# A change to a kernel

A Trainium2 kernel in raw Bass. Each change is traced through the code before it is run; then its result is given, and at the end why.

## The inputs

From the reference program:

~~~python
kernel_name = 'mk_seq_preln_d2_jaxref_r8_b31a83'
~~~

The reference program's inputs, by name, type and shape:

~~~text
L0_attn_x: float32 [16, 256, 128]
L0_attn_Wqkv: float32 [128, 384]
L0_attn_bqkv: float32 [384]
L0_attn_Wout: float32 [128, 128]
L0_attn_bout: float32 [128]
L0_ffn_wf: float32 [128, 128]
L0_ffn_uf: float32 [128, 128]
L0_ffn_bf: float32 [128]
L0_ffn_wi: float32 [128, 128]
L0_ffn_ui: float32 [128, 128]
L0_ffn_bi: float32 [128]
L0_ffn_wc: float32 [128, 128]
L0_ffn_uc: float32 [128, 128]
L0_ffn_bc: float32 [128]
L0_ffn_wo: float32 [128, 128]
L0_ffn_uo: float32 [128, 128]
L0_ffn_bo: float32 [128]
L0_ffn_in_c: float32 [128]
L1_attn_w_qkv: float32 [384, 128]
L1_attn_w_out: float32 [128, 128]
L1_ffn_Wr: float32 [128, 16]
L1_ffn_br: float32 [16]
L1_ffn_W1: float32 [16, 128, 256]
L1_ffn_b1: float32 [16, 256]
L1_ffn_W2: float32 [16, 256, 128]
L1_ffn_b2: float32 [16, 128]
~~~

## The kernel

This version passes the check below. Parts that the changes do not touch are left out, as marked.

~~~python
from contextlib import ExitStack
import concourse.bass as bass
from concourse import mybir
F32 = mybir.dt.float32
BF16 = mybir.dt.bfloat16
I32 = mybir.dt.int32
U32 = mybir.dt.uint32
ALU = mybir.AluOpType
ACT = mybir.ActivationFunctionType
AX = mybir.AxisListType
P = 128
B = 16
S = 256
D = 128
H = 16
HD = D // H
TT = S // P
# ... lines 18 to 39 left out
        self.sem = ctx.enter_context(nc.semaphore(name))
        self.per = per
    def at(self, b, part=None):
        value = b * self.per + (self.per if part is None else part)
        assert not isinstance(value, int) or value > 0
        return value
    def due(self, b, part=None):
        value = b * self.per + (self.per if part is None else part)
        return not isinstance(value, int) or value > 0
# ... lines 49 to 52 left out
def inverse_root(t, pool, var, root, mark, b):
    y, v = root[:, 0, :], root[:, 1, :]
    steady(pool, t)
    pool.tensor_scalar(v, var, 1.0 / D, EPS, ALU.mult, ALU.add).then_inc(mark.sem, 1)
    pool.wait_ge(mark.sem, mark.at(b, 1))
    pool.tensor_tensor(y, v, t["power"][:, 0:TT], ALU.pow).then_inc(mark.sem, 1)
def normalized_by_vector(dve, X, mv, root, dst, mark, norm, b):
    dve.wait_ge(mark.sem, mark.at(b))
    for i in range(TT):
        dve.tensor_scalar(dst[:, i, :], X[:, 2 * b + i, :], mv[:, i, 1:2], root[:, 0, i:i + 1], ALU.subtract, ALU.mult).then_inc(norm.sem, 1)
# ... lines 63 to 95 left out
def attention_and_recurrence(nc, ctx, t, out_dbg=None):
# ... lines 97 to 100 left out
    with ExitStack() as scope:
# ... lines 102 to 189 left out
        def active(n, lag):
            return not isinstance(n, int) or 0 <= n - lag < B
        def at(n, first):
            return isinstance(n, int) and n == first
# ... lines 194 to 266 left out
        def _(pool):
            identity(pool, t)
            def setup():
                pool.memset(zeros[:, :], 0.0).then_inc(setup_done.sem, 1)
                pool.wait_ge(w_in.sem, w_in.at(0))
                pool.tensor_scalar(gates_uh[:, :, :], gates_u[:, :, :], 0.5, None, ALU.mult).then_inc(setup_done.sem, 1)
                pool.tensor_scalar(gates_bh[:, :], gates_b[:, :], 0.5, None, ALU.mult).then_inc(setup_done.sem, 1)
                pool.wait_ge(setup_done.sem, 3)
                pool.tensor_scalar(state[:, :], zeros[:, :], c_start[:, 0:1], 2.0, ALU.add, ALU.mult)\
                    .then_inc(setup_done.sem, 1)
            def layer_norm(b, mv, root, dst, rt, nm):
                wide = lambda m: m.rearrange("p (i o) -> p i o", o=1).broadcast_to([P, TT, D])
                pool.wait_ge(rt.sem, rt.at(b))
                steady(pool, t)
                pool.tensor_tensor(dst[:, :, :], X[:, bass.ds(2 * b, 2), :], wide(mv[:, :, 1]), ALU.subtract).then_inc(nm.sem, 1)
                pool.wait_ge(nm.sem, nm.at(b, 1))
                pool.tensor_tensor(dst[:, :, :], dst[:, :, :], wide(root[:, 0, :]), ALU.mult).then_inc(nm.sem, 1)
# ... lines 284 to 300 left out
            def iteration(n, r):
# ... lines 302 to 330 left out
                if at(n, -2):
                    pool.wait_ge(qk_w_in.sem, qk_w_in.at(0))
                    pool.tensor_scalar(bqk_s[:, :], bqk[:, :], SCALE, None, ALU.mult).then_inc(bias_set.sem, 1)
# ... lines 334 to 338 left out
                if active(n, 2):
# ... lines 340 to 345 left out
                    pool.tensor_tensor(xb[q][:, :, :], X[:, bass.ds(2 * b, 2), :],
                                       bo[:, :].rearrange("p (o d) -> p o d", o=1).broadcast_to([P, TT, D]), ALU.add)\
# ... lines 348 to 358 left out
        def _(dve):
# ... lines 360 to 381 left out
            def step_carried(b):
# ... lines 383 to 386 left out
                dve.scalar_tensor_tensor(out=carried[:, :, :], in0=gate[:, :, :], scalar=1.0, in1=carry[:, :, :], op0=ALU.add, op1=ALU.mult)\
                    .then_inc(cell.sem, 1)
            def step_state(b):
                dve.wait_ge(cell.sem, cell.at(b, 1))
                dve.scalar_tensor_tensor(out=state[:, :], in0=carried[:, 0, :], scalar=0.5, in1=carried[:, 1, :], op0=ALU.mult, op1=ALU.add)\
                    .then_inc(cell.sem, 1)
            def quotient(b):
# ... lines 394 to 399 left out
                dve.tensor_tensor(on[:, :, :].rearrange("p i (h d) -> p i h d", d=HD), heads[:, :, :, 0:HD],
                                  rz[:, :, :].rearrange("p i (h o) -> p i h o", o=1).broadcast_to([P, TT, H, HD]), ALU.mult)\
                    .then_inc(on_s.sem, 1)
            def iteration(n, r):
# ... lines 404 to 408 left out
                for s in range(8):
# ... lines 410 to 423 left out
                    if s == 0 and at(n, 2):
                        dve.wait_ge(bo_p.sem, bo_p.at(0))
                        dve.tensor_tensor(bo[:, :], p_out[:, 0:D], bo[:, :], ALU.add).then_inc(bo_set.sem, 1)
# ... lines 427 to 442 left out
                    if s == 6 and active(n, 3):
# ... lines 444 to 446 left out
                        dve.tensor_tensor(X[:, bass.ds(2 * b, 2), :], p_tok[:, 0:S].rearrange("p (i d) -> p i d", i=TT), xb[r][:, :, :], ALU.add)\
# ... lines 448 to 788 left out
E = 16
HID = 256
TOP = 2
# ... lines 792 to 794 left out
MOST_TILES = (TOP * TOKENS + E * (P - 1)) // P
ROW = D + 2
NOWHERE = 4 * TOKENS
PAIR = 2
STORED = 3
# ... lines 800 to 814 left out
assert (EARLY_OF * S * TOP - E * (P - 1)) // P >= EARLY
EXPERT = HID + 2 + 2 * D
EXPERT_ROW = EXPERT + D // 2
def linear_attention_and_routing(nc, ctx, t):
    def sig(name, per=1):
        return Signal(nc, ctx, name, per)
    with ExitStack() as scope:
# ... lines 822 to 833 left out
        roots = tmp("roots", [P, B + 3, 3, 2 * TT])
# ... lines 835 to 840 left out
        ex, rl = tmp("ex", [P, TT, 2 * D]), tmp("rl", [P, TT, 2 * D])
        feat = [tmp(f"feat_{r}", [P, TT, 2 * D]) for r in range(PAIR)]
# ... lines 843 to 845 left out
        pay = [tmp(f"pay_{r}", [P, TOP, TT, ROW]) for r in range(STORED)]
        xn4T = tmp("xn4T", [P, S])
        ids = tmp("ids", [P, B, TOP, TT], I32)
        logits, odds, z = tmp("logits", [P, TT, E]), tmp("odds", [P, TOP, TT]), tmp("z", [P, TT])
        best = tmp("best", [P, TT, 8])
        where = tmp("where", [P, TT, 8], U32)
        hot = [tmp(f"hot_{r}", [P, TT, TOP, E]) for r in range(PAIR)]
        sel = [tmp(f"sel_{r}", [P, 2 + TT, E], BF16) for r in range(PAIR)]
        place, mine = [tmp(f"place_{r}", [P, TT + 1, E]) for r in range(PAIR)], tmp("mine", [P, TT, TOP, E])
        pos = [tmp(f"pos_{r}", [P, TT, TOP], U32) for r in range(STORED)]
        counts = place[(B - 1) % PAIR][:, TT, :]
# ... lines 857 to 863 left out
        v3_s, t_s, rot_s, el_s, feat_s = sig("v3_s"), sig("t_s", 3), sig("rot_s"), sig("el_s", 2), sig("feat_s")
        kv_p, kv_s, qfT_p, qfT_s, o_p = sig("kv_p"), sig("kv_s"), sig("qfT_p"), sig("qfT_s"), sig("o_p")
        o_s, onT3_p, onT3_s, u_p, x3_s = sig("o_s", 2), sig("onT3_p"), sig("onT3_s"), sig("u_p"), sig("x3_s")
        st4, nm4, mv_set = sig("st4"), sig("nm4", 2), sig("mv_set")
        x4T_p, x4T_s, lg_p, lg_s, odds_s = sig("x4T_p"), sig("x4T_s"), sig("lg_p"), sig("lg_s"), sig("odds_s", TT)
        top_s, hot_s, pay_s = sig("top_s", 4), sig("hot_s"), sig("pay_s", 2)
        rank_p, pos_s = sig("rank_p"), sig("pos_s", 4)
        sent = [sig(f"sent{q}", 16 * TT * TOP) for q in range(STORED)]
        t["pos_s"], t["sent"], t["rank_p"], t["nm4"] = pos_s, sent, rank_p, nm4
# ... lines 873 to 889 left out
        def active(n, lag):
            return not isinstance(n, int) or 0 <= n - lag < B
        def at(n, first):
            return isinstance(n, int) and n == first
# ... lines 894 to 910 left out
        def count_tiles(then, dve, of, more, least):
            then(dve.tensor_tensor(full[:, :], of, w["region"][:, :], ALU.subtract))
            then(dve.tensor_scalar(counti[:, :], full[:, :], more, least, ALU.add, ALU.max))
            then(dve.tensor_scalar(counti[:, :], counti[:, :], 7, None, ALU.logical_shift_right))
            then(dve.tensor_copy(tiles[0][:, lead:], counti[:, :]))
        def add_up(then, dve):
            for j, s in enumerate((1, 2, 4, 8)):
                a, b = tiles[j % 2], tiles[(j + 1) % 2]
                then(dve.tensor_tensor(b[:, lead:], a[:, lead:], a[:, lead - s:lead - s + E], ALU.add))
        def place_tiles(then, dve, at, step):
            if step == 0:
                then(dve.tensor_scalar(passed[:, 1:], tiles[0][:, lead:], w["iota_t"][:, 0:1], None, ALU.is_le))
            if step == 1:
                then(dve.tensor_reduce(at[:, 0:1], passed[:, 1:], AX.X, ALU.add))
            if step == 2:
                then(dve.tensor_tensor(which[:, :], passed[:, 0:E], passed[:, 1:], ALU.subtract))
            if step == 3:
                then(dve.tensor_tensor(which[:, :], which[:, :], offset[:, :], ALU.mult))
            if step == 4:
                then(dve.tensor_reduce(prevt[:, :], which[:, :], AX.X, ALU.add))
            if step == 5:
                then(dve.scalar_tensor_tensor(out=at[:, 1:2], in0=at[:, 0:1], scalar=float(STRIDE), in1=prevt[:, :], op0=ALU.mult, op1=ALU.add))
            if step == 6:
                then(dve.tensor_scalar(at[:, 1:2], at[:, 1:2], w["iota_t"][:, 0:1], float(E * STRIDE), ALU.add, ALU.min))
            if step == 7:
                then(dve.tensor_scalar(at[:, 0:1], at[:, 0:1], float(E - 1), None, ALU.min))
        def pack_table(dve, i, n):
# ... lines 938 to 941 left out
            for j, (ahead, n_tiles) in enumerate(((1, n + 2), (2, n))):
                dve.wait_ge(mark, 2 + j)
                dve.scalar_tensor_tensor(out=tf[:, 0, 0:n_tiles], in0=tf[:, 0, ahead:n_tiles + ahead], scalar=float(E ** ahead),
                                         in1=tf[:, 0, 0:n_tiles], op0=ALU.mult, op1=ALU.add).then_inc(mark, 1)
            dve.scalar_tensor_tensor(out=tf[:, 1, 0:n], in0=tf[:, 1, 1:n + 1], scalar=float(1 << PLACE_BITS),
                                     in1=tf[:, 1, 0:n], op0=ALU.mult, op1=ALU.add).then_inc(mark, 1)
            dve.wait_ge(mark, 5)
            dve.tensor_copy(tablei[:, :, i * EARLY:i * EARLY + n], tf[:, :, 0:n]).then_inc(table.sem, 1)
        def plan_early(dve, then, n, site):
            step = (n - EARLY_OF - 5) * SITES + site
            if step == 0:
                dve.wait_ge(pos_s.sem, pos_s.at(EARLY_OF - 1, 1))
                dve.wait_ge(zeros_set.sem, zeros_set.at(0))
                then(dve.tensor_tensor(full[:, :], place[(EARLY_OF - 1) % PAIR][:, TT, :], w["region"][:, :], ALU.subtract))
            if step == 1:
                then(dve.tensor_scalar(counti[:, :], full[:, :], 0.0, 0.0, ALU.add, ALU.max))
# ... lines 958 to 961 left out
            if 4 <= step < 8:
                a, b, s = tiles[step % 2], tiles[(step + 1) % 2], 1 << step - 4
                then(dve.tensor_tensor(b[:, lead:], a[:, lead:], a[:, lead - s:lead - s + E], ALU.add))
            if step == 8:
                then(dve.tensor_scalar(capped[:, :], tiles[0][:, lead - 1:], float(EARLY), None, ALU.min))
            if step == 9:
                then(dve.tensor_scalar(offset[:, :], tiles[0][:, lead - 1:lead - 1 + E], -1.0, None, ALU.mult))
# ... lines 969 to 972 left out
        def plan_rest(dve, then, half):
            if half == 0:
                dve.wait_ge(pos_s.sem, pos_s.at(B - 1, 1))
# ... lines 976 to 978 left out
            if half == 1:
                then(dve.tensor_tensor(offset[:, :], taken[:, :], tiles[0][:, lead - 1:lead - 1 + E], ALU.subtract))
                for step in range(8):
                    place_tiles(then, dve, here[1], step)
        def rest_planner(dve):
            then = stepper(dve, plan)
            return lambda half: plan_rest(dve, then, half)
        def rest_turned(pe):
            pe.wait_ge(plan.sem, plan.at(0, PLAN_STEPS))
            pe.wait_ge(row_s[0].sem, row_s[0].at(0, 2))
            table_turned(pe, 1, TILES - EARLY)
        def table_turned(pe, i, n):
            for j in range(2):
                pe.transpose(p_h[0:1, j * n:(j + 1) * n], here[i][0:n, j:j + 1], ident[0:n, 0:n]).then_inc(table_p[i].sem, 1)
        def banks_free(pe):
            pe.wait_ge(x3T_s.sem, x3T_s.at(B - 1))
            pe.wait_ge(qfT_s.sem, qfT_s.at(B - 1))
            pe.wait_ge(onT3_s.sem, onT3_s.at(B - 1))
            pe.wait_ge(x4T_s.sem, x4T_s.at(B - 1))
            pe.wait_ge(rot_s.sem, rot_s.at(B - 1))
            pe.wait_ge(v3_s.sem, v3_s.at(B - 1))
            pe.wait_ge(kv_s.sem, kv_s.at(B - 1))
            pe.wait_ge(o_s.sem, o_s.at(B - 1))
            pe.wait_ge(x3_s.sem, x3_s.at(B - 1))
            pe.wait_ge(pos_s.sem, pos_s.at(B - 1, 1))
        def sums_free(dve):
            dve.wait_ge(x3_s.sem, x3_s.at(B - 1))
        then = experts(nc, ctx, scope, t, ([p_ta, p_tb], [p_qkv[:, 0:512], p_qkv[:, 512:1024]], [p_kvo, p_u, p_h, p_r]),
                       dict(pe=banks_free, dve=sums_free, rest=rest_planner, pack=pack_table, rest_turned=rest_turned))
        block = scope.enter_context(nc.Block())
        @block.sync
        def _(sp):
            sp.dma_start(w["b_all"][:, :], t["b2_dram"][0]).then_inc(w["biases_in"].sem, 16)
            for dst, src in t["w3_loads"]:
                sp.dma_start(dst, src).then_inc(w["loaded3"].sem, 16)
            sp.wait_ge(fill_set.sem, fill_set.at(0))
            sp.dma_start(disp[E * REGION:E * REGION + P, :], w["fill"][:, 0, :]).then_inc(w["loaded3"].sem, 16)
            sp.wait_ge(bsplit.sem, bsplit.at(0))
            for i in range(PARTS):
                sp.dma_start(w["bp"][i:i + 1, :, :].bitcast(BF16), bparts[:, i, :]).then_inc(w["loaded3"].sem, 16)
            blanks = disp[0:E * REGION, :].rearrange("(e r) d -> e r d", e=E)
            for c in range(N_BLANK):
                n = BLANK if c + 1 < N_BLANK else 1
                if c >= BLANKS:
                    sp.wait_ge(blank[c % BLANKS].sem, blank[c % BLANKS].at(c // BLANKS - 1))
                sp.dma_start(blanks[:, c * BLANK * P:(c * BLANK + n) * P, :].rearrange("e (p n) d -> p e (n d)", n=n),
                             w["fill"][:, 0:n, :].rearrange("p (o n) d -> p o (n d)", o=1).broadcast_to([P, E, n * ROW]))\
                    .then_inc(blank[c % BLANKS].sem, 16)
            then["sp"](sp)
        @block.gpsimd
        def _(pool):
            pool.wait_ge(w["loaded"].sem, w["loaded"].at(0))
            for r in range(PAIR):
                pool.memset(KVones[r][:, :, D:D + H], 1.0).then_inc(s2.sem, 1)
            pool.iota(ids[:, :, :, :], pattern=[[TOP * TT, B], [1, TOP], [TOP, TT]], base=0, channel_multiplier=TOP * TT * B,
                      allow_small_or_imprecise_dtypes=True).then_inc(s2.sem, 1)
            for i in range(2):
                pool.memset(tiles[i][:, 0:E // 2], 0.0).then_inc(zeros_set.sem, 1)
            pool.memset(passed[:, 0:1], 1.0).then_inc(zeros_set.sem, 1)
            pool.memset(w["fill"][:, :, 0:D + 1], 0.0).then_inc(fill_set.sem, 1)
            pool.memset(w["fill"][:, :, D + 1:ROW].bitcast(I32), NOWHERE).then_inc(fill_set.sem, 1)
            pool.memset(w["bp"][:, :, :], 0.0).then_inc(bsplit.sem, 1)
            pool.wait_ge(w["biases_in"].sem, w["biases_in"].at(0))
            pool.tensor_copy(bparts[:, 0, :], w["b_all"][:, :]).then_inc(bsplit.sem, 1)
            pool.wait_ge(bsplit.sem, bsplit.at(0, 2))
            pool.tensor_tensor(brest[:, :], w["b_all"][:, :], bparts[:, 0, :], ALU.subtract).then_inc(bsplit.sem, 1)
            pool.wait_ge(bsplit.sem, bsplit.at(0, 3))
            pool.tensor_copy(bparts[:, 1, :], brest[:, :]).then_inc(bsplit.sem, 1)
            pool.wait_ge(bsplit.sem, bsplit.at(0, 4))
            pool.tensor_tensor(brest[:, :], brest[:, :], bparts[:, 1, :], ALU.subtract).then_inc(bsplit.sem, 1)
            pool.wait_ge(bsplit.sem, bsplit.at(0, 5))
            pool.tensor_copy(bparts[:, 2, :], brest[:, :]).then_inc(bsplit.sem, 1)
            def scatter(b, i, k):
                q = b % STORED
                pool.indirect_dma_start(out=disp, out_offset=bass.IndirectOffsetOnAxis(ap=pos[q][:, i, k:k + 1], axis=0),
                                        in_=pay[q][:, k, i, :], in_offset=None).then_inc(sent[q].sem, 16)
            def root_power(m, q):
                if not (active(m, 0) or active(m, 3)):
                    return
                pool.wait_ge(var_s.sem, var_s.at(m))
# ... lines 1059 to 1065 stand in the diff
                        c = b * S // (BLANK * P)
                        pool.wait_ge(blank[c % BLANKS].sem, blank[c % BLANKS].at(c // BLANKS))
                    pool.wait_ge(pos_s.sem, pos_s.at(b))
                    pool.wait_ge(ids_up.sem, ids_up.at(b))
# ... lines 1070 to 1075 stand in the diff
        def _(dve):
            def root_shift(m):
                if not (active(m, 0) or active(m, 3)):
                    return
                dve.wait_ge(power_s.sem, power_s.at(m))
                dve.scalar_tensor_tensor(out=root[m][:, 1, :], in0=mv[m % PAIR][:, :, 1], scalar=-1.0, in1=root[m][:, 0, :],
                                         op0=ALU.mult, op1=ALU.mult).then_inc(shift_s.sem, 1)
            def wide(ap, shape):
                return ap.broadcast_to(shape)
            early_step, early_ready = spaced(dve, early)
            def site(n, s):
                if 0 <= (n - EARLY_OF - 5) * SITES + s < EARLY_STEPS:
                    early_ready()
                    plan_early(dve, early_step, n, s)
            def iteration(n, r):
                outs = p_kvo[:, :].rearrange("p (i c) -> p i c", i=TT)
                if at(n, 0):
                    dve.wait_ge(w["loaded"].sem, w["loaded"].at(0))
                    dve.tensor_scalar(uoh[:, :], w["uo"][:, :], 0.5, None, ALU.mult).then_inc(mv_set.sem, 1)
                    for q in range(PAIR):
# ... lines 1096 to 1110 stand in the diff
                    dve.wait_ge(pos_s.sem, pos_s.at(b, 3))
                    with nc.allow_low_precision(reason="one term of each sum is not zero, and it is a whole number"):
                        dve.tensor_reduce(pos[b % STORED][:, :, :], mine[:, :, :, :], AX.X, ALU.add).then_inc(pos_s.sem, 1)
                if active(n, 2):
                    b = n - 2
                    dve.wait_ge(qkv_p.sem, qkv_p.at(b))
                    if rot_s.due(b - 1):
                        dve.wait_ge(rot_s.sem, rot_s.at(b - 1))
                    qkp = p_qkv[:, :].rearrange("p (i c) -> p i c", i=TT)[:, :, 0:2 * D]
                    halves = [x.rearrange("p i (g a d) -> p i g a d", a=2, d=HD // 2) for x in (qkp, t2[:, :, :], w["sinf"][:, :, :])]
                    dve.tensor_tensor(halves[1][:, :, :, 1, :], halves[0][:, :, :, 0, :], halves[2][:, :, :, 1, :], ALU.mult)\
                        .then_inc(t_s.sem, 1)
                    dve.tensor_tensor(halves[1][:, :, :, 0, :], halves[0][:, :, :, 1, :], halves[2][:, :, :, 0, :], ALU.mult)\
                        .then_inc(t_s.sem, 1)
                site(n, 1)
                if active(n, 3):
                    b = n - 3
                    dve.wait_ge(kv_p.sem, kv_p.at(b))
                    if o_p.due(b - 1):
                        dve.wait_ge(o_p.sem, o_p.at(b - 1))
                    dve.tensor_tensor(KVm[:, :], p_kvo[:, 0:D + H], w["kv_mask"][:, :], ALU.mult).then_inc(kv_s.sem, 1)
                if active(n, 2):
                    b = n - 2
                    dve.wait_ge(t_s.sem, t_s.at(b, 2))
                    dve.tensor_tensor(qkp, qkp, w["cosf"][:, :, :], ALU.mult).then_inc(t_s.sem, 1)
                root_shift(n - 1)
                if active(n, 0):
                    b = n
                    dve.wait_ge(hT_p.sem, hT_p.at(b))
                    dve.tensor_tensor(X[:, bass.ds(2 * b, 2), :], p_h[:, 0:S].rearrange("p (i d) -> p i d", i=TT), X[:, bass.ds(2 * b, 2), :], ALU.add)\
                        .then_inc(x2_s.sem, 1)
                if n == EARLY_OF + 9:
                    pack_table(dve, 0, EARLY)
                if n == B + 4:
                    then["own"](dve, 0)
                if active(n, 5):
                    b = n - 5
                    dve.wait_ge(lg_p.sem, lg_p.at(b))
                    dve.tensor_tensor(logits[:, :, :], p_r[:, 0:TT * E].rearrange("p (i e) -> p i e", i=TT),
                                      wide(w["br"][:, :].rearrange("p (o e) -> p o e", o=1), [P, TT, E]), ALU.add).then_inc(lg_s.sem, 1)
                site(n, 2)
                if active(n, 3):
                    b = n - 3
                    dve.wait_ge(o_p.sem, o_p.at(b))
                    dve.reciprocal(den[:, :, :], outs[:, :, D:D + H]).then_inc(o_s.sem, 1)
                if active(n, 5):
                    b = n - 5
                    dve.wait_ge(lg_s.sem, lg_s.at(b))
                    if odds_s.due(b - 1):
                        dve.wait_ge(odds_s.sem, odds_s.at(b - 1))
                    for i in range(TT):
                        dve.max(best[:, i, :], logits[:, i, :]).then_inc(top_s.sem, 1)
                if active(n, 3):
                    b = n - 3
                    if onT3_p.due(b - 1):
                        dve.wait_ge(onT3_p.sem, onT3_p.at(b - 1))
                    dve.wait_ge(o_s.sem, o_s.at(b, 1))
                    dve.scalar_tensor_tensor(out=on3[:, :, :].rearrange("p i (h d) -> p i h d", d=HD),
                                             in0=wide(den[:, :, :].rearrange("p i (h o) -> p i h o", o=1), [P, TT, H, HD]), scalar=1e6,
                                             in1=outs[:, :, 0:D].rearrange("p i (h d) -> p i h d", d=HD), op0=ALU.min, op1=ALU.mult).then_inc(o_s.sem, 1)
                if active(n, 5):
                    b = n - 5
                    for i in range(TT):
                        dve.wait_ge(top_s.sem, top_s.at(b, 1 + i))
                        dve.max_index(where[:, i, :], best[:, i, :], logits[:, i, :]).then_inc(top_s.sem, 1)
                site(n, 3)
                if active(n, 2):
                    b = n - 2
                    dve.wait_ge(t_s.sem, t_s.at(b))
                    if el_s.due(b - PAIR):
                        dve.wait_ge(el_s.sem, el_s.at(b - PAIR))
                    dve.wait_ge(v3_s.sem, v3_s.at(b))
                    dve.tensor_tensor(rot[b % PAIR][:, :, :], qkp, t2[:, :, :], ALU.add).then_inc(rot_s.sem, 1)
                if active(n, 5):
                    b = n - 5
                    dve.wait_ge(top_s.sem, top_s.at(b))
                    dve.tensor_tensor(hot[b % PAIR][:, :, :, :], wide(w["iota_e"][:, :].rearrange("p (a o e) -> p a o e", a=1, o=1), [P, TT, TOP, E]),
                                      wide(where[:, :, 0:TOP].rearrange("p i (k o) -> p i k o", o=1), [P, TT, TOP, E]), ALU.is_equal)\
                        .then_inc(hot_s.sem, 1)
                site(n, 4)
                if active(n, 5):
                    b = n - 5
                    if at(b, 0):
                        dve.memset(odds[:, 0, :], 1.0).then_inc(mv_set.sem, 1)
                        dve.wait_ge(mv_set.sem, 2 * PAIR + 2)
                    dve.wait_ge(odds_s.sem, odds_s.at(b))
                    dve.tensor_tensor(z[:, :], odds[:, 0, :], odds[:, 1, :], ALU.add).then_inc(pay_s.sem, 1)
                if active(n, 0):
                    b = n
                    dve.wait_ge(x2_s.sem, x2_s.at(b))
                    if shift_s.due(b - PAIR):
                        dve.wait_ge(shift_s.sem, shift_s.at(b - PAIR))
                    dve.bn_stats(mv[b % PAIR][:, 0:TT, :], both_tokens(X, b)).then_inc(st3.sem, 1)
                if active(n, 5):
                    b = n - 5
                    dve.wait_ge(hot_s.sem, hot_s.at(b))
                    if rank_p.due(b - PAIR):
                        dve.wait_ge(rank_p.sem, rank_p.at(b - PAIR))
                    dve.tensor_tensor(sel[b % PAIR][:, 1:1 + TT, :], hot[b % PAIR][:, :, 0, :], hot[b % PAIR][:, :, 1, :], ALU.add).then_inc(sel_s.sem, 1)
                if active(n, 5):
                    b = n - 5
                    dve.wait_ge(pay_s.sem, pay_s.at(b, 1))
                    dve.reciprocal(z[:, :], z[:, :]).then_inc(pay_s.sem, 1)
                site(n, 5)
                if active(n, 3):
                    b = n - 3
                    dve.wait_ge(u_p.sem, u_p.at(b))
                    dve.wait_ge(nm3.sem, nm3.at(b))
                    dve.tensor_tensor(X[:, bass.ds(2 * b, 2), :], p_u[:, 0:S].rearrange("p (i d) -> p i d", i=TT), X[:, bass.ds(2 * b, 2), :], ALU.add)\
                        .then_inc(x3_s.sem, 1)
                if active(n, 5):
                    b = n - 5
                    dve.wait_ge(rank_p.sem, rank_p.at(b))
                    if at(b, 0):
                        dve.wait_ge(t["count_set"].sem, 2)
                    ranks = p_r[:, 64:64 + (TT + 1) * E].rearrange("p (i e) -> p i e", i=TT + 1)
                    taken = place[(b - 1) % PAIR][:, TT, :] if b else count[:, :]
                    if b:
# ... lines 1229 to 1234 stand in the diff
                    dve.wait_ge(x3_s.sem, x3_s.at(b))
                    dve.wait_ge(shift_s.sem, shift_s.at(b + 1))
# ... lines 1237 to 1259 stand in the diff
            then["dve"](dve)
        @block.scalar
        def _(act):
            def iteration(n, r):
                if active(n, 6):
                    b = n - 6
                    if b >= STORED:
                        act.wait_ge(sent[b % STORED].sem, sent[b % STORED].at(b // STORED - 1))
                    act.activation(pay[b % STORED][:, :, :, D + 1].bitcast(I32), ids[:, b, :, :], ACT.Copy).then_inc(ids_up.sem, 1)
                    act.wait_ge(shift_s.sem, shift_s.at(b + 3))
                    for i in range(TT):
                        act.activation(pay[b % STORED][:, :, i, 0:D], X[:, bass.ds(2 * b + i, 1), :].broadcast_to([P, TOP, D]), ACT.Identity,
                                       bias=root[b + 3][:, 1, TT + i:TT + i + 1], scale=root[b + 3][:, 0, TT + i:TT + i + 1]).then_inc(nm4.sem, 1)
                if active(n, 1):
                    b = n - 1
                    act.wait_ge(z_p.sem, z_p.at(b))
                    if hT_p.due(b - PAIR):
                        act.wait_ge(hT_p.sem, hT_p.at(b - PAIR))
                    act.activation(hT[b % PAIR][:, :], p_h[:, 0:S], ACT.Tanh, bias=w["bo"][:, 0:1]).then_inc(h_s.sem, 1)
                if active(n, 6):
                    b = n - 6
                    act.wait_ge(x4T_p.sem, x4T_p.at(b))
                    if lg_p.due(b - 1):
                        act.wait_ge(lg_p.sem, lg_p.at(b - 1))
                    act.activation(xn4T[:, :], p_tb[:, 0:S], ACT.Copy).then_inc(x4T_s.sem, 1)
                if active(n, 4):
                    b = n - 4
                    act.wait_ge(qfT_p.sem, qfT_p.at(b))
                    if o_p.due(b - 1):
                        act.wait_ge(o_p.sem, o_p.at(b - 1))
                    act.activation(qfT[:, :], p_ta[:, 0:S], ACT.Copy).then_inc(qfT_s.sem, 1)
                if active(n, 3):
                    b = n - 3
                    act.wait_ge(qkv_p.sem, qkv_p.at(b))
                    act.wait_ge(t_s.sem, t_s.at(b))
                    if kv_p.due(b - PAIR):
                        act.wait_ge(kv_p.sem, kv_p.at(b - PAIR))
                    if at(b, 0):
                        act.wait_ge(s2.sem, PAIR + 1)
                    act.activation(KVones[b % PAIR][:, :, 0:D], p_qkv[:, :].rearrange("p (i c) -> p i c", i=TT)[:, :, 2 * D:3 * D], ACT.Copy)\
                        .then_inc(v3_s.sem, 1)
                if active(n, 2):
                    b = n - 2
                    act.wait_ge(shift_s.sem, shift_s.at(b))
                    act.wait_ge(x2_s.sem, x2_s.at(b))
                    if x3T_p.due(b - PAIR):
                        act.wait_ge(x3T_p.sem, x3T_p.at(b - PAIR))
                    for i in range(TT):
                        act.activation(xn3[b % PAIR][:, i, :], X[:, 2 * b + i, :], ACT.Identity, bias=root[b][:, 1, i:i + 1],
                                       scale=root[b][:, 0, i:i + 1]).then_inc(nm3.sem, 1)
                if active(n, 6):
                    b = n - 6
                    act.wait_ge(top_s.sem, top_s.at(b, TT))
                    if pos_s.due(b - 1, 2):
                        act.wait_ge(pos_s.sem, pos_s.at(b - 1, 2))
                    for i in range(TT):
                        act.activation(odds[:, 1, i:i + 1], best[:, i, 0:1], ACT.Exp, bias=best[:, i, 1:2], scale=-1.0).then_inc(odds_s.sem, 1)
                if active(n, 4):
                    b = n - 4
                    act.wait_ge(onT3_p.sem, onT3_p.at(b))
                    if u_p.due(b - 1):
                        act.wait_ge(u_p.sem, u_p.at(b - 1))
                    act.activation(on3T[:, :], p_tb[:, 0:S], ACT.Copy).then_inc(onT3_s.sem, 1)
                if active(n, 2):
                    b = n - 2
                    act.wait_ge(x3T_p.sem, x3T_p.at(b))
                    if qkv_p.due(b - PAIR):
                        act.wait_ge(qkv_p.sem, qkv_p.at(b - PAIR))
                    act.activation(xn3T[b % PAIR][:, :], p_ta[:, 0:S], ACT.Copy).then_inc(x3T_s.sem, 1)
                if active(n, 3):
                    b = n - 3
                    act.wait_ge(rot_s.sem, rot_s.at(b))
                    if feat_s.due(b - 1):
                        act.wait_ge(feat_s.sem, feat_s.at(b - 1))
                    act.activation(ex[:, :, :], rot[b % PAIR][:, :, :], ACT.Exp).then_inc(el_s.sem, 1)
                    act.activation(rl[:, :, :], rot[b % PAIR][:, :, :], ACT.Relu).then_inc(el_s.sem, 1)
            pipeline(act, iteration, 6)
            act.wait_ge(fill_set.sem, fill_set.at(0))
            act.activation(warm[:, :], w["fill"][:, 0, 0:1], ACT.Gelu)
            then["act"](act)
        @block.tensor
        def _(pe):
# ... lines 1342 to 1348 left out
            def iteration(n, r):
# ... lines 1350 to 1375 left out
                if active(n, 6):
                    b = n - 6
                    pe.wait_ge(nm4.sem, nm4.at(b))
# ... lines 1379 to 1382 left out
                    turn(p_tb, pay[b % STORED][:, 0, :, :]).then_inc(x4T_p.sem, 1)
                if active(n, 4):
                    b = n - 4
                    pe.wait_ge(feat_s.sem, feat_s.at(b))
# ... lines 1387 to 1389 left out
                    for i in range(TT):
                        mm = pe.matmul(p_kvo[:, 0:D + H], feat[b % PAIR][:, i, D:2 * D], KVones[b % PAIR][:, i, :], start=(i == 0), stop=(i == 1))
                    mm.then_inc(kv_p.sem, 1)
                if active(n, 4):
# ... lines 1394 to 1398 left out
                    turn(p_ta, feat[b % PAIR]).then_inc(qfT_p.sem, 1)
# ... lines 1400 to 1403 left out
                if active(n, 6):
                    b = n - 6
                    pe.wait_ge(x4T_s.sem, x4T_s.at(b))
                    if b:
                        pe.wait_ge(pos_s.sem, pos_s.at(b - 1, 1))
# ... lines 1409 to 1452 left out
def experts(nc, ctx, scope, t, banks, before):
# ... lines 1454 to 1468 left out
    yb = [own[i][:, :, :].rearrange("p h c -> p (h c)")[:, 0:NB * TOP * D].rearrange("p (n c) -> p n c", n=NB) for i in range(2 * B // NB)]
# ... lines 1470 to 1503 left out
    def expert_pool(pool):
        def step(i, k, r):
# ... lines 1506 to 1509 left out
            for h in range(tiles_of(i)):
                pool.indirect_dma_start(out=back, out_offset=bass.IndirectOffsetOnAxis(ap=rows[r][:, h, D + 1:ROW].bitcast(U32), axis=0), in_=y[r][:, h, :],
                                        in_offset=None, bounds_check=TOP * TOKENS - 1, oob_is_err=False).then_inc(yout[r].sem, 16)
        pipeline(pool, step)
    def expert_sp(sp):
        sp.wait_ge(table.sem, 1)
        def step(i, k, r):
            if i is None:
                return
            if isinstance(i, int) and i == 0:
                for q in range(STORED):
                    sp.wait_ge(t["sent"][q].sem, t["sent"][q].at((EARLY_OF - 1 - q) // STORED))
# ... lines 1522 to 1524 left out
            if isinstance(i, int) and i == R3:
# ... lines 1526 to 1528 left out
                for q in range(STORED):
                    sp.wait_ge(t["sent"][q].sem, t["sent"][q].at((B - 1 - q) // STORED))
# ... lines 1531 to 1533 left out
            for h in range(tiles_of(i)):
                at = nc.s_assert_within((word >> PLACE_BITS * h) & ((1 << PLACE_BITS) - 1), 0, E * STRIDE,
                                        skip_runtime_bounds_check_because="plan_tiles clamps every place to E * STRIDE") * P
# ... lines 1537 to 1540 left out
        bv = back.rearrange("(p n k) d -> p n (k d)", p=P, k=TOP)
# ... lines 1542 to 1564 left out
    def expert_dve(dve):
# ... lines 1566 to 1570 left out
        def step(i, k, r):
            if i is not None and not (isinstance(i, int) and i <= COPIED):
                copy_own(dve, i, k, r)
            for j, q, kq in behind(i, k, r, 4):
# ... lines 1575 to 1578 left out
                dve.tensor_tensor(y[q][:, 0:n, :], p_y[q % 4][:, 0:n * D].rearrange("p (h d) -> p h d", h=n),
                                  rows[q][:, 0:n, D:D + 1].broadcast_to([P, n, D]), ALU.mult).then_inc(y_s.sem, 2)
# ... lines 1581 to 1588 left out
        def normalized_kept(b):
            if b == 0:
                dve.wait_ge(t["nm4"].sem, t["nm4"].at(B - 1))
                dve.tensor_scalar(gain, gain, 1.0, None, ALU.add).then_inc(gain_s.sem, 1)
                dve.wait_ge(gain_s.sem, gain_s.at(0))
            for h in range(TT):
                dve.tensor_scalar(X[:, TT * b + h, :], X[:, TT * b + h, :], gain[:, b, h:h + 1], shift[:, b, h:h + 1], ALU.mult, ALU.add)\
# ... lines 1596 to 1598 left out
        for c in range(2 * B // NB):
            sl = X[:, c * NB:(c + 1) * NB, :]
            dve.wait_ge(rows_in[c].sem, last_rows[c] + 16)
            dve.tensor_tensor(sl, sl, yb[c][:, :, 0:D], ALU.add).then_inc(sum_s.sem, 1)
            dve.wait_ge(sum_s.sem, sum_s.at(c, 1))
            dve.tensor_tensor(sl, sl, yb[c][:, :, D:2 * D], ALU.add).then_inc(sum_s.sem, 1)
# ... lines 1605 to 1677 left out
def program(nc, x, Wqkv, bqk, bv, Wout, bout, gates_w, gates_u, gates_b, in_c, wo, uo, bo, Wqkv2, Wout2, Wr, br, W1, W2, b2, cosf, sinf, out):
    with ExitStack() as ctx:
# ... lines 1680 to 1688 left out
        t["back"] = nc.dram_tensor("back", [TOP * TOKENS, D], F32).ap()
# ... lines 1690 to 1693 left out
                           before=sb("before", [P, P], BF16), ones16=sb("ones16", [P, P], BF16), iota_e=sb("iota_e", [P, E]),
# ... lines 1695 to 1751 left out
~~~

## The check

Each version is built for the chip and then run in the instruction-level simulator with its race detector on. The run must end, and the outputs must be finite and agree with the reference within bounds. A version can fail by a data race, a semaphore race, a deadlock, NaN or inf, wrong values, a read of memory that it has not written, or a refusal by the build. The simulator fills memory that was never written with NaN and refuses most reads of bytes that still belong to an earlier tile. The race detector takes semaphore waits and drains, with what follows from them, as order. Queue order serves between TensorE's matmuls and transposes, except in the row-tile case below; on another engine it does not order a compute instruction's write after an earlier compute instruction's read, whatever the distance. It also counts as data races, when nothing orders them, two engines on one PSUM bank and 32-partition quadrant, reads included; two matmuls from different row tiles of one tiling mode into one bank and quadrant; and two Pool instructions in which different Q7 cores both read or both write the same 16 partitions, the cores being counted from each operand's start partition. A wait on an engine's compute instruction covers its earlier compute instructions. Most reads of SBUF or PSUM bytes last written under another tensor's name are refused, padding included.

## Change 1, to the kernel above

~~~diff
--- before.py
+++ after.py
@@ -1059,7 +1059,8 @@
                 pool.tensor_tensor(root[m][:, 0, :], root[m][:, 2, :], t["power"][:, :], ALU.pow).then_inc(power_s.sem, 1)
             def iteration(n, r):
                 o = 1 - r
-                root_power(n, r)
+                if not active(n, 6):
+                    root_power(n, r)
                 if active(n, 5):
                     b = n - 5
                     if b * S % (BLANK * P) == 0:
@@ -1070,6 +1071,8 @@
                     for i in range(TT):
                         for k in range(TOP):
                             scatter(b, i, k)
+                            if i == 0 and k == 0:
+                                root_power(n, r)
             pipeline(pool, iteration, 5)
             then["pool"](pool)
         @block.vector
@@ -1096,15 +1099,6 @@
                         dve.memset(mv[q][:, :, :], 1.0).then_inc(mv_set.sem, 1)
                         dve.memset(sel[q][:, :, :].bitcast(F32), 0.0).then_inc(mv_set.sem, 1)
                     dve.wait_ge(mv_set.sem, 1 + 2 * PAIR)
-                if active(n, 3):
-                    b = n - 3
-                    dve.wait_ge(el_s.sem, el_s.at(b))
-                    if qfT_p.due(b - PAIR):
-                        dve.wait_ge(qfT_p.sem, qfT_p.at(b - PAIR))
-                    if kv_p.due(b - PAIR):
-                        dve.wait_ge(kv_p.sem, kv_p.at(b - PAIR))
-                    dve.scalar_tensor_tensor(out=feat[b % PAIR][:, :, :], in0=ex[:, :, :], scalar=1.0, in1=rl[:, :, :], op0=ALU.min, op1=ALU.add)\
-                        .then_inc(feat_s.sem, 1)
                 site(n, 0)
                 if active(n, 6):
                     b = n - 6
@@ -1229,6 +1223,23 @@
                         dve.wait_ge(pos_s.sem, pos_s.at(b - 1, 1))
                     dve.tensor_tensor(place[b % PAIR][:, :, :], ranks, wide(taken.rearrange("p (o e) -> p o e", o=1), [P, TT + 1, E]), ALU.add)\
                         .then_inc(pos_s.sem, 1)
+                if active(n, 5):
+                    b = n - 5
+                    dve.wait_ge(pay_s.sem, pay_s.at(b))
+                    dve.wait_ge(nm4.sem, nm4.at(b))
+                    if b >= STORED:
+                        dve.wait_ge(sent[b % STORED].sem, sent[b % STORED].at(b // STORED - 1))
+                    dve.tensor_tensor(pay[b % STORED][:, :, :, D], odds[:, :, :],
+                                      wide(z[:, :].rearrange("p (o i) -> p o i", o=1), [P, TOP, TT]), ALU.mult).then_inc(pos_s.sem, 1)
+                if active(n + 1, 3):
+                    b = n - 2
+                    dve.wait_ge(el_s.sem, el_s.at(b))
+                    if qfT_p.due(b - PAIR):
+                        dve.wait_ge(qfT_p.sem, qfT_p.at(b - PAIR))
+                    if kv_p.due(b - PAIR):
+                        dve.wait_ge(kv_p.sem, kv_p.at(b - PAIR))
+                    dve.scalar_tensor_tensor(out=feat[b % PAIR][:, :, :], in0=ex[:, :, :], scalar=1.0, in1=rl[:, :, :], op0=ALU.min, op1=ALU.add)\
+                        .then_inc(feat_s.sem, 1)
                 site(n, 6)
                 if active(n, 3):
                     b = n - 3
@@ -1237,23 +1248,15 @@
                     dve.bn_stats(mv[(b + 3) % PAIR][:, TT:2 * TT, :], both_tokens(X, b)).then_inc(st4.sem, 1)
                 if active(n, 5):
                     b = n - 5
-                    dve.wait_ge(pay_s.sem, pay_s.at(b))
-                    dve.wait_ge(nm4.sem, nm4.at(b))
-                    if b >= STORED:
-                        dve.wait_ge(sent[b % STORED].sem, sent[b % STORED].at(b // STORED - 1))
-                    dve.tensor_tensor(pay[b % STORED][:, :, :, D], odds[:, :, :],
-                                      wide(z[:, :].rearrange("p (o i) -> p o i", o=1), [P, TOP, TT]), ALU.mult).then_inc(pos_s.sem, 1)
+                    dve.wait_ge(pos_s.sem, pos_s.at(b, 1))
+                    dve.tensor_tensor(mine[:, :, :, :], hot[b % PAIR][:, :, :, :],
+                                      wide(place[b % PAIR][:, 0:TT, :].rearrange("p i (o e) -> p i o e", o=1), [P, TT, TOP, E]), ALU.mult).then_inc(pos_s.sem, 1)
                 if active(n, 0) or active(n, 3):
                     if active(n, 0):
                         dve.wait_ge(st3.sem, st3.at(n))
                     if active(n, 3):
                         dve.wait_ge(st4.sem, st4.at(n - 3))
                     dve.tensor_scalar(root[n][:, 2, :], mv[n % PAIR][:, :, 2], 1.0 / D, EPS, ALU.mult, ALU.add).then_inc(var_s.sem, 1)
-                if active(n, 5):
-                    b = n - 5
-                    dve.wait_ge(pos_s.sem, pos_s.at(b, 1))
-                    dve.tensor_tensor(mine[:, :, :, :], hot[b % PAIR][:, :, :, :],
-                                      wide(place[b % PAIR][:, 0:TT, :].rearrange("p i (o e) -> p i o e", o=1), [P, TT, TOP, E]), ALU.mult).then_inc(pos_s.sem, 1)
                 site(n, 7)
             then["bits"](dve)
             pipeline(dve, iteration, 6)
~~~

### Trace

1. Hunks, in order.
 - Pool front of `iteration`: `root_power(n, r)` now runs only under `if not active(n, 6)`. Touches `root[m][:, 0, :]`, `var_s`, `power_s`.
 - Pool scatter loop: `root_power(n, r)` is added after the scatter with `i == 0 and k == 0`. Same buffers and semaphores.
 - DVE top: the `feat` block for b = n - 3 is removed, with its waits on `el_s`, `qfT_p`, `kv_p`.
 - DVE after `place`: the `pay[..., D]` block is moved up (`pay_s`, `nm4`, `sent`, `pos_s`), and `feat` is re-added for b = n - 2 under `active(n + 1, 3)`.
 - DVE tail: `mine` moves ahead of the `var_s` instruction, and the old copies go.

2. Which trips call `root_power` where? `active(n, 6)` is 6 <= n < 22, since B = 16. The scatter loop stands under `active(n, 5)`, 5 <= n < 21. `root_power` itself returns unless 0 <= m < 16 or 3 <= m < 19. `n` is a Python integer, as `root[m]` and `if b:` use it so.
 - n = 0 to 4: front call only, one each.
 - n = 6 to 18: loop call only, one each.
 - n = 19, 20: a call that returns.
 - n = 5: `active(5, 6)` asks 0 <= -1, false, so the front call runs. `active(5, 5)` asks 0 <= 0, true, so the loop call runs as well.
 The two conditions differ by one lag, so m = 5 is done twice.

3. Does anything suppress the second call at n = 5? The guard in `root_power` is `if not (active(m, 0) or active(m, 3)): return`; both are true for 5. `pool.wait_ge(var_s.sem, var_s.at(m))` is already met. The instruction writes `root[5][:, 0, :]` again and increments `power_s` again. Nothing closes it.

4. Who reads `root[5][:, 0, :]`? DVE `root_shift(5)` in its iteration 6 waits `power_s.at(5)`, which is 6 with one increment per m. The first pow of m = 5 brings the count from 5 to 6. DVE then reads `root[5][:, 0, :]` while the second pow, behind `pos_s.at(0)`, `ids_up.at(0)` and one scatter, may still write those bytes. The Pool waits before the second pow cover `pos_s` up to 4, whose reduce stands in DVE iteration 6 before `root_shift(5)`, so they do not cover that read. It is a write beside a read on another engine without order. The values are equal, but the accesses are unordered. The ACT reads of `root[5]` follow `shift_s` and do not wait for the second pow either.

5. What follows for later m? After the second pow `power_s` is 7. `root_shift(6)` in DVE iteration 7 waits `power_s.at(6)` = 7, which the duplicate of m = 5 satisfies. The real write of `root[6][:, 0, :]` brings the count to 8. So `scalar_tensor_tensor(... in1=root[6][:, 0, :])` is not ordered after the Pool write; the same holds for m = 7 to 18, each wait being one increment short. If a read came early it could also meet unwritten bytes, as each m has its own slot in `roots`.

6. Does a stop come before that? Pool iteration 5 needs `pos_s.at(0)` = 4, which DVE gives at the top of iteration 6 (`mine` reduce under `active(n, 6)`), and `ids_up.at(0)`, the first ACT instruction of iteration 6. The first pow for m = 5 already ran. For n = 6, root_power(6) waits for `pos_s.at(1)`, given in DVE iteration 7 before `root_shift(6)`. No cycle there.

7. Moved `pay` block: it waits `nm4.at(b)`, from ACT iteration b + 6, which needs `shift_s.at(b + 3)`, issued in DVE iteration b + 4. Program order of `pos_s` increments stays place, pay, mine, reduce, so `pos_s.at(b - 1, 2)` and `pos_s.at(b, 3)` keep their meaning.

8. Moved `feat`: `active(n + 1, 3)` gives 0 <= n - 2 < 16, b = n - 2, all 16 values. It carries its three waits with it. `el_s.at(n - 2)` comes from ACT iteration n + 1, whose `rot_s.at(n - 2)` and `shift_s.at(n - 1)` are both issued earlier in DVE iteration n. The PE order between them is partly left out, so no more can be said; `mine` against `var_s` has no shared bytes.

9. Weighing: the duplicate at n = 5 is certain in the program. It makes the second write of `root[5][:, 0, :]` unordered with DVE's read, and then leaves every later `power_s` wait one short. All `power_s` increments are on Pool in sequence, so the wait itself is not ambiguous; the memory accesses are what lack order. NaN from an early read is possible but depends on timing. The forecast is a data race on `root`, between Pool and DVE.

Verdict before the run: it fails with a data race (chance of passing: 3 in 100).

### Result

The version read memory that it had not written, or went out of bounds.

~~~text
RuntimeError: Attempt to read data for sbuf tensor roots (id: 112) accessed memory that's potentially conflicting with
  - KS_1 (line 105, 
~~~

## Trying a fix

Step 5 found it, from step 2's double call at m = 5. The refused tensor `roots` (id: 112) fits its early reads from m = 6; `KS_1` (line 105, then cut) is likely the bytes' earlier owner. The front guard must use the loop's lag, 5, giving one pow per m.

~~~diff
--- before.py
+++ after.py
@@ -1060,5 +1060,5 @@
             def iteration(n, r):
                 o = 1 - r
-                if not active(n, 6):
+                if not active(n, 5):
                     root_power(n, r)
                 if active(n, 5):
~~~

Front calls now cover n = 0 to 4 and loop calls n = 5 to 18, so `power_s.at(m)` counts exactly the pow of m. The new path for m = 5 waits for `pos_s.at(0)`, given at the top of DVE iteration 6 before `root_shift(5)`, and for `ids_up.at(0)`, which needs only `shift_s` of older trips. The moved `feat` could still meet a cycle through left-out PE lines, but `pay`, `mine` and `feat` keep their waits, so passing is likely. Chance of passing: 88 in 100.

The patched version passed the check.

The run confirms that a front guard at lag 5 clears the refusal; the patched version was not run on a chip. The patch cures the fault and adds no wait. Its one cost is that the pow of m = 5 now stands behind the waits on `blank[0]`, `pos_s.at(0)` and `ids_up.at(0)` and behind one scatter. The try says too little of `ids_up.at(0)`: it stands first in ACT's iteration 6, behind all of ACT's earlier trips, whose waits also name `x2_s`, `rot_s`, `t_s` and semaphores that PE raises. That part of its order rests on left-out PE lines. The tie to `KS_1` as earlier owner rests on left-out lines, and the moved DVE blocks passed only together.

## Why change 1 failed

A wait for at least a count names the pow of m only while each m adds one increment to `power_s`. Before the change, one unguarded `root_power(n, r)` at the head of Pool's `iteration` gave that. A chip would be harmed by the doubled call: the Trainium skill's architecture page says that engines run in parallel and synchronize only through semaphores, so DVE could use stale values.

The trace in hindsight. Steps 2 to 5 reach the cause; step 9 ranked its effects wrongly. It says "NaN from an early read is possible but depends on timing" and puts the race first. It did not apply the check's rule that most reads of bytes last written under another tensor's name are refused, though step 5 had noted "it could also meet unwritten bytes".

Printed lines showed the early read to be likely. The pow for m = 6 stands behind `pos_s.at(1)`, which DVE raises in its iteration 7 shortly before `root_shift(6)`, and then behind `ids_up.at(1)` and a `scatter`. Step 6 recorded that order for deadlock only, and never asked which side arrives first.

The race on `root[5]` in step 4 follows from the code but was not reported. The patched version lacks it, since m = 5 is written once. Step 8 left the PE order open; the passing run met no deadlock there.

To carry over. When a call is split between two guarded sites, list the trips on which each guard holds and check that every trip that needs the call makes it exactly once. If one call is doubled, follow the semaphore one count ahead to the first read it releases, and ask what those bytes hold then.
